# A change to a kernel

A Trainium2 kernel in raw Bass. Each change is traced through the code before it is run; then its result is given, and at the end why.

## The inputs

From the reference program:

~~~python
kernel_name = 'mk_decoder_preln_d1_seqx_r8_5bf762'
~~~

The reference program's inputs, by name, type and shape:

~~~text
x: float32 [32, 128, 128]
ctx_1024: float32 [32, 128, 128]
fside_Bx16xSxS2_0: float32 [32, 16, 128, 128]
fside_SxS2_0: float32 [128, 128]
mask_BxS2_bf0: bool [32, 128]
L0_attn_Wq: float32 [128, 128]
L0_attn_Wk: float32 [128, 128]
L0_attn_Wv: float32 [128, 128]
L0_attn_Wf: float32 [128, 256]
L0_attn_g_norm_w: float32 [32]
L0_attn_Wo: float32 [128, 128]
L0_xattn_Wq: float32 [128, 128]
L0_xattn_bq: float32 [128]
L0_xattn_Wk: float32 [128, 128]
L0_xattn_bk: float32 [128]
L0_xattn_Wv: float32 [128, 128]
L0_xattn_bv: float32 [128]
L0_xattn_Wo: float32 [128, 128]
L0_xattn_bo: float32 [128]
L0_ffn_wi: float32 [512, 128]
L0_ffn_bi: float32 [512]
L0_ffn_wo: float32 [128, 512]
L0_ffn_bo: float32 [128]
L0_ffn_lora_A: float32 [8, 16, 128]
L0_ffn_lora_B: float32 [8, 512, 16]
L0_ffn_gate_w: float32 [8, 128]
L0_ffn_gate_b: float32 [8]
~~~

## The kernel

This version passes the check below. Parts that the changes do not touch are left out, as marked.

~~~python
import concourse.bass as bass
from concourse import mybir
from contextlib import ExitStack
B, T, D = 32, 128, 128
GH, GK, GM = 4, 32, 64
XH, XD = 16, 8
XG = 4
NI = XH // XG
F, E, R = 512, 8, 16
FC = F // 128
PAIRS = B // 2
GROUP = 4
GROUPS = B // GROUP
# ... lines 14 to 27 left out
def decoder(nc, x, ctx_in, fside, amask, kmask, g_wq, g_wk, g_wv, g_wf, g_norm, g_wo,
            x_wq, x_bq, x_wk, x_bk, x_wv, x_bv, x_wo, x_bo,
            wi, bi, wo, bo, lora_a, lora_b, gate_w, gate_b, out):
    fp32, fp32r, u8 = mybir.dt.float32, mybir.dt.float32r, mybir.dt.uint8
    ALU, ACT, AX = mybir.AluOpType, mybir.ActivationFunctionType, mybir.AxisListType
    stack = ExitStack()
    with stack:
        def sb(name, shape, dt=fp32):
            return stack.enter_context(nc.sbuf_tensor(name, shape, dt))
        def sem(name):
            return stack.enter_context(nc.semaphore(name))
        X = sb("X", [128, B, D])
        ident = sb("ident", [128, 128])
        ones = sb("ones", [128, 128])
# ... lines 42 to 49 left out
        g_wo_raw = sb("g_wo_raw", [128, 128])
        g_wo_sb = sb("g_wo_sb", [128, 128])
        g_norm_col = sb("g_norm_col", [128, 1])
# ... lines 53 to 60 left out
        x_wT = sb("x_wT", [128, 4, 128])
        bq_raw = sb("bq_raw", [128, 1])
        bq_col = sb("bq_col", [128, 1])
        bk_col = sb("bk_col", [128, 1])
        bv_col = sb("bv_col", [128, 1])
        bv_wide = sb("bv_wide", [128, 128])
        bo_row = sb("bo_row", [1, 128])
        x_bias = sb("x_bias", [128, 128])
        in_head = sb("in_head", [128, XH])
        k_mask = sb("k_mask", [128, XG])
        half_mask = sb("half_mask", [128, 128])
        amask_sb = sb("amask_sb", [128, 128])
        kmask_sb = sb("kmask_sb", [128, B * 128], u8)
        la_raw = sb("la_raw", [128, 128])
        gw_raw = sb("gw_raw", [E, 128])
        woT = sb("woT", [128, FC, 128])
        laT = sb("laT", [128, 128])
        gwT = sb("gwT", [128, E])
        bi_col = sb("bi_col", [128, FC])
        neg_bi = sb("neg_bi", [128, FC])
        fbo_row = sb("fbo_row", [1, 128])
        twos = sb("twos", [1, 128])
        f_bias = sb("f_bias", [128, 128])
        gb_sb = sb("gb_sb", [128, E])
# ... lines 85 to 91 stand in the diff
        xs = sb("xs", [128, 2, 2, NT], fp32r)
        um = sb("um", [128, 2, 2, 2, NT], fp32r)
        wi_s = sb("wi_s", [128, 2, F], fp32r)
        lb_s = sb("lb_s", [128, 2, F], fp32r)
        SHARED = 20736
        shared = sb("shared", [128, SHARED])
        at = [0]
        def carve(shape):
# ... lines 100 to 102 left out
            part = shared[:, at[0]:at[0] + n]
            at[0] += n
            assert at[0] <= SHARED
            names = "abcde"[:len(shape) - 1]
            if len(names) == 1:
# ... lines 108 to 117 stand in the diff
        s_const = sem("constants_made")
        s_passed = sem("waits_passed")
        s_cstep = sem("constant_step")
        s_wT = sem("weights_transposed")
        s_wcopy = sem("transposed_weights_copied")
# ... lines 123 to 160 stand in the diff
            ins.then_inc(s_cstep, 1)
            pool.wait_ge(s_cstep, pool_steps[0])
        def fill(pool, *tiles):
            for tile, value in tiles:
                pool_step(pool, nc.gpsimd.memset(tile[:], value))
# ... lines 166 to 171 left out
        def setup_identity(pool):
            fill(pool, (minus_half, -0.5), (minus_one, -1.0), (slot_eps, GK * EPS), (eps_tile, EPS), (ident, 0.0))
            keep(pool, ident, ALU.not_equal, 0, [[-1, 128]], 1, other=1.0)
            pool.sem_inc(s_ident, 1)
        def setup_slot_masks(pool):
            fill(pool, (tri_centred, 1.0 / GATE_DIV), (head_mask, 1.0), (mask_a, -float(GK) ** -0.5), (mask_b, -1.0))
            for m in (tri_centred, mask_a, mask_b):
                keep(pool, m, ALU.is_ge, 0, [[1, 128]], -1)
            pool_step(pool, nc.gpsimd.tensor_scalar(tri_centred[0:T // 2, :], tri_centred[0:T // 2, :], -1.0 / GATE_DIV, None,
                                                    ALU.add))
            for g in range(2):
                rows = head_mask[64 * g:64 * g + 64, :]
# ... lines 184 to 189 stand in the diff
            in_block(pool, in_head, XH, XD)
            pool.sem_inc(s_const, 1)
        def turn_weights(pieces):
            for place, weight, unit in pieces:
                last = nc.tensor.transpose(place, weight, unit)
            last.then_inc(s_wT, 1)
        def setup_tensor_0(pe):
            pe.wait_ge(s_xw, XW)
            turn_weights((bank(6)[:, 128 * i:128 * i + 128], x_w_raw[:, i, :], ident[:]) for i in range(4))
# ... lines 199 to 253 stand in the diff
        qbd = carve([128, 2, 2, 2, 128])
        Ep = carve([128, 2, 2, 256])
        sp_ = carve([128, 2, 2, 256])
        spT = carve([128, 2, 2, 2, 128])
        vS = carve([128, 2, 2, 128])
        Am = carve([128, 2 * GH, 128])
        lg = carve([128, 2 * GH, GM])
        mx = carve([128, 2 * GH])
        rs = carve([128, 2, 2 * GH])
        pp = carve([128, 2, 256])
        ppT = carve([128, 2, 2, 2, 128])
        Bm = carve([128, 2 * GH, 128])
        un = carve([128, 2, 256])
        sq = carve([128, 256])
        ss = carve([128, 2 * GH])
        rt = carve([128, 2 * GH])
        rr = carve([128, 2 * GH])
        ss2 = carve([128, 2 * GH])
        on = carve([128, 2 * GH, GK])
# ... lines 273 to 278 left out
        G = {n: sem("g_" + n) for n in (
# ... lines 280 to 283 left out
        def bc(ap, n):
            return ap[:, None, :].broadcast_to([128, n, ap.shape[1]])
        def inner(ap, n):
            return ap[:, :, None].broadcast_to([128, ap.shape[1], n])
        def gsa_tensor(pe, t, par, gate, turn, intra, mix, finish, ahead, weigh=None):
            def x_turned():
# ... lines 290 to 292 left out
                for b in range(2):
                    last = nc.tensor.transpose(bank(2)[:, 128 * b:128 * b + 128], xn[:, b, :], ident[:])
# ... lines 295 to 317 left out
            def s_turned():
# ... lines 319 to 322 left out
                for b in range(2):
                    for c in range(2):
                        i = 2 * b + c
                        last = nc.tensor.transpose(bank(2)[:, 128 * i:128 * i + 128], sp_[:, q, b, 128 * c:128 * c + 128], ident[:])
# ... lines 327 to 337 left out
            def slot_logits():
                p, q = t - 2, par
                need(pe, G["am"], p + 1)
                for b in range(2):
                    for h in range(GH):
# ... lines 343 to 345 left out
            def weights_turned():
# ... lines 347 to 349 left out
                for b in range(2):
                    for c in range(2):
                        i = 2 * b + c
                        last = nc.tensor.transpose(bank(7)[:, 128 * i:128 * i + 128], pp[:, b, 128 * c:128 * c + 128], ident[:])
# ... lines 354 to 366 left out
            def outputs():
# ... lines 368 to 370 left out
                for b in range(2):
                    for h in range(GH):
                        last = nc.tensor.matmul(bank(6)[:, 128 * b + GK * h:128 * b + GK * h + GK], Bm[:, 4 * (h % 2) + 2 * b + h // 2, :],
# ... lines 374 to 419 left out
        def gsa_scalar(act, t, par, gate, turn, intra, mix, finish, ahead, weigh=None):
            def x_turned():
                need(act, G["xTp"], t + 1)
                need(act, G["vp"], t - 1)
                nc.scalar.copy(xT[:, par, :, :], bank(2)[:, 0:256].rearrange("p (b t) -> p b t", b=2)).then_inc(G["xT"], 1)
# ... lines 425 to 452 left out
            def values():
# ... lines 454 to 456 left out
                nc.scalar.copy(vS[:, q, :, :], bank(3)[:, 0:256].rearrange("p (b v) -> p b v", b=2)).then_inc(G["v"], 1)
            def s_turned():
# ... lines 459 to 461 left out
                nc.scalar.copy(spT[:, q, :, :, :].rearrange("p b c t -> p (b c t)"), bank(2)).then_inc(G["sT"], 1)
# ... lines 463 to 465 left out
            def weights_turned():
# ... lines 467 to 469 left out
                nc.scalar.copy(ppT[:, q, :, :, :].rearrange("p b c t -> p (b c t)"), bank(7)).then_inc(G["ppT"], 1)
            def outputs():
# ... lines 472 to 474 left out
                nc.scalar.copy(un[:, q, :], bank(6)[:, 0:256]).then_inc(G["un"], 1)
            def outputs_turned():
# ... lines 477 to 479 left out
                nc.scalar.copy(onT[:].rearrange("p b t -> p (b t)"), bank(2)[:, 0:256]).then_inc(G["onT"], 1)
# ... lines 481 to 508 left out
        def gsa_stats(dve, p):
            need(dve, G["aggr"], 2 * p)
            for b in range(2):
                nc.vector.bn_stats(stats[:, b, :], X[:, 2 * p + b, :]).then_inc(G["stats"], 1)
# ... lines 513 to 516 left out
        def gsa_vector(dve, t, par, gate, turn, intra, mix, finish, ahead, sums=None, squares=None):
            def log_sigmoid():
# ... lines 519 to 522 left out
                nc.vector.scalar_tensor_tensor(LS[:].rearrange("p b n -> p (b n)"),
                                               banks[:, 0:2, :].rearrange("p b n -> p (b n)"), 0.0,
                                               wk[:].rearrange("p b n -> p (b n)"), ALU.min, ALU.subtract).then_inc(G["ls"], 1)
            def silu():
# ... lines 527 to 529 left out
                nc.vector.tensor_tensor(qkT[:, q, :, :, :].rearrange("p w b t -> p (w b t)"), bank(0), sg[:],
                                        ALU.mult).then_inc(G["silu"], 1)
            def slots():
# ... lines 533 to 536 left out
                nc.vector.scalar_tensor_tensor(sp_[:, q, :, :].rearrange("p b m -> p (b m)"),
                                               dec[:].rearrange("p b m -> p (b m)"), 1.0, bank(3),
                                               ALU.subtract, ALU.mult).then_inc(G["s"], 1)
            def causal_attention():
# ... lines 541 to 543 left out
                nc.vector.tensor_tensor(Am[:], banks[:, 4:6, :].rearrange("p a (h t) -> p (a h) t", t=128),
                                        bc(mask_a[:], 2 * GH), ALU.mult).then_inc(G["am"], 1)
            def slot_logits():
# ... lines 547 to 549 left out
                nc.vector.tensor_tensor(lgp, lgp, Ep[:, q, :, :].rearrange("p b (h m) -> p (b h) m", m=GM), ALU.mult).then_inc(G["lgts"], 1)
            def slot_maxima():
# ... lines 552 to 554 left out
                nc.vector.tensor_reduce(mx[:], lgp, AX.X, ALU.max).then_inc(G["mx"], 1)
                need(dve, G["mx"], p + 1)
                need(dve, G["pp"], p)
                nc.vector.tensor_tensor(lg[:], lgp, inner(mx[:], GM), ALU.subtract).then_inc(G["shift"], 1)
            def slot_sums():
                p, q = t - 2, par
                need(dve, G["p"], p + 1)
                nc.vector.tensor_reduce(rs[:, q, :], lg[:], AX.X, ALU.add).then_inc(G["sum"], 1)
            def causal_mix():
# ... lines 564 to 566 left out
                nc.vector.tensor_tensor(Bm[:], banks[:, 6:8, :].rearrange("p a (h t) -> p (a h) t", t=128),
                                        bc(mask_b[:], 2 * GH), ALU.mult).then_inc(G["bm"], 1)
            def mean_squares():
# ... lines 570 to 572 left out
                nc.vector.tensor_reduce(ss[:], sq[:].rearrange("p (h v) -> p h v", v=GK), AX.X, ALU.add).then_inc(G["ss"], 1)
            def add_to_stream():
# ... lines 575 to 577 left out
                nc.vector.tensor_tensor(x1, bank(3)[:, 0:256].rearrange("p (b d) -> p b d", b=2), x1, ALU.add).then_inc(G["x1"], 1)
# ... lines 579 to 601 left out
        def gsa_rstd(pool, p):
# ... lines 603 to 605 left out
            nc.gpsimd.tensor_tensor(lower[:, 0:2], meanvar[:, 0:2, 0], minus_one[:, 0:2], ALU.mult).then_inc(G["lower"], 1)
            nc.gpsimd.tensor_tensor(vareps[:, 0:2], meanvar[:, 0:2, 1], eps_tile[:, 0:2], ALU.add).then_inc(G["vareps"], 1)
# ... lines 608 to 612 left out
            nc.gpsimd.tensor_tensor(neg_mean[:, 0:2], lower[:, 0:2], rstd[:, 0:2], ALU.mult).then_inc(G["neg"], 1)
        def gsa_pool(pool, t, par, gate, turn, intra, mix, finish, ahead, norms=None):
            def heads_apart():
# ... lines 616 to 620 left out
                nc.gpsimd.tensor_tensor(qbd[:, q, :, :, :], queries, heads, ALU.mult).then_inc(G["qbd"], 1)
            def squares():
# ... lines 623 to 625 left out
                nc.gpsimd.tensor_tensor(sq[:], un[:, q, :], un[:, q, :], ALU.mult).then_inc(G["sq"], 1)
            def floors():
# ... lines 628 to 630 left out
                nc.gpsimd.tensor_tensor(rt[:], rs[:, q, :], rs[:, q, :], ALU.mult).then_inc(G["rt"], 1)
                need(pool, G["rt"], p + 1)
                nc.gpsimd.tensor_tensor(rt[:], rt[:], slot_eps[:, 0:2 * GH], ALU.mult).then_inc(G["rt1"], 1)
            def root():
# ... lines 635 to 638 left out
                nc.gpsimd.tensor_tensor(ss2[:], rt[:], ss[:], ALU.add).then_inc(G["rt2"], 1)
                need(pool, G["rt2"], p + 1)
                need(pool, G["on"], p)
                nc.gpsimd.tensor_tensor(rr[:], ss2[:], minus_half[:, 0:2 * GH], ALU.pow).then_inc(G["r"], 1)
            def outputs_normalised():
# ... lines 644 to 646 left out
                nc.gpsimd.tensor_tensor(on[:], un[:, q, :].rearrange("p (h v) -> p h v", v=GK), inner(rr[:], GK),
                                        ALU.mult).then_inc(G["on"], 1)
            def slot_weights():
# ... lines 650 to 652 left out
                nc.gpsimd.tensor_tensor(pp[:].rearrange("p b m -> p (b m)"), lg[:].rearrange("p h m -> p (h m)"),
                                        Ep[:, q, :, :].rearrange("p b m -> p (b m)"), ALU.mult).then_inc(G["pp"], 1)
# ... lines 655 to 668 left out
        def gsa_peeled(tick, t):
            tick(t, t % 2, *(0 <= t - k < PAIRS for k in (0, 1, 2, 3, 4, -1)))
# ... lines 671 to 694 left out
        C = {n: sem("c_" + n) for n in (
            "stats", "aggr", "vareps", "rstd", "xn", "xbias", "Tp", "T", "qkp", "q", "k", "kbd", "cm", "fm",
            "sc", "tt", "ex", "rc", "rx", "Rp", "RT", "pt", "ptD", "ptA", "pv", "oT", "yv", "v", "x2")}
        s_ctx = [sem(f"c_ctx_loaded{i}") for i in range(2)]
        s_fs = [sem(f"c_fside_loaded{i}") for i in range(2)]
# ... lines 700 to 705 left out
        def x_masks(dve, k):
            need(dve, C["fm"], k)
            km = kmask_sb[:, bass.ds(k * T, T)]
            nc.vector.scalar_tensor_tensor(cm[:], km, -3.0e38, half_mask[:], ALU.mult, ALU.add).then_inc(C["cm"], 1)
        def x_biases(pool, k, m, q):
# ... lines 711 to 713 left out
            nc.gpsimd.tensor_tensor(fm[:, q, :, :], fs[:, q, :, :], bc(cm[:], XH), ALU.add).then_inc(C["fm"], 1)
        def x_tensor(pe, m, q, norm, project, scores, attend, finish):
# ... lines 716 to 727 left out
            def inputs_turned():
# ... lines 729 to 735 left out
                nc.tensor.transpose(bank(0)[:, 128:256], ctxb[:, q, :], ident[:]).then_inc(C["Tp"], 1)
            def reciprocals_turned():
                need(pe, C["rx"], n)
                need(pe, C["oT"], n - 1)
                nc.tensor.transpose(bank(7)[:, 0:128], rx[:].rearrange("p h d -> p (h d)"), ident[:]).then_inc(C["Rp"], 1)
            def queries_keys():
                need(pe, C["T"], n + 3)
                nc.tensor.matmul(bank(0)[:, 0:128], x_wT[:, 0, :], xT2[:], start=True, stop=True)
                nc.tensor.matmul(bank(0)[:, 128:256], x_wT[:, 1, :], cT[:, q, :], start=True, stop=True).then_inc(C["qkp"], 1)
# ... lines 745 to 795 left out
        def x_scalar(act, m, q, norm, project, scores, attend, finish):
# ... lines 797 to 804 left out
            def inputs_turned():
# ... lines 806 to 808 left out
                nc.scalar.copy(cT[:, q, :], bank(0)[:, 128:256]).then_inc(C["T"], 1)
            def queries_keys():
                need(act, C["qkp"], n + 3)
                need(act, C["sc"], 4 * n + 4)
                nc.scalar.activation(qx[:, q, :], bank(0)[:, 0:128], ACT.Identity, bias=bq_col[:],
                                     scale=0.5 * float(XD) ** -0.5).then_inc(C["q"], 1)
                need(act, C["kbd"], n + 2)
                nc.scalar.activation(kx[:], bank(0)[:, 128:256], ACT.Identity, bias=bk_col[:]).then_inc(C["k"], 1)
            def reciprocals_turned():
                need(act, C["Rp"], n)
                need(act, C["oT"], n - 1)
                nc.scalar.copy(RT[:], bank(7)[:, 0:128]).then_inc(C["RT"], 1)
            def weights_turned():
                need(act, C["pt"], 4 * n + 4)
                need(act, C["pv"], n - 1)
                nc.scalar.copy(PTs[:, q, 3, :], bank(3)).then_inc(C["ptA"], 1)
# ... lines 825 to 843 left out
        def x_vector(dve, m, q, norm, project, scores, attend, finish):
# ... lines 845 to 864 left out
            def normalise():
                need(dve, C["rstd"], n + 4)
                need(dve, C["Tp"], n + 3)
                nc.vector.tensor_scalar(xn2[:], x_row(m, q, 3), meanvar[:, 0, 0:1], rstd[:, 0:1],
                                        ALU.subtract, ALU.mult).then_inc(C["xn"], 1)
            def outputs():
                need(dve, C["pv"], n)
                need(dve, C["yv"], n + 1)
                nc.vector.tensor_tensor(oTs[:], bank(7)[:, 0:128], RT[:], ALU.mult).then_inc(C["oT"], 1)
# ... lines 874 to 880 left out
            def reciprocals_spread():
                need(dve, C["rc"], n + 1)
                need(dve, C["Rp"], n)
                nc.vector.tensor_copy(rx[:], inner(rc[:], XD)).then_inc(C["rx"], 1)
            def add_to_stream():
                need(dve, C["yv"], n + 2)
                need(dve, C["xbias"], n)
                nc.vector.tensor_tensor(x_row(m, q, -1), bank(0)[:, 0:128], x_row(m, q, -1), ALU.add).then_inc(C["x2"], 1)
            def values():
                need(dve, C["yv"], n + 2)
                need(dve, C["pv"], n)
                dst = vp[:, o, :].rearrange("p (i j w) -> p i j w", i=NI, j=XG)[:, :, :, 0:XD]
                nc.vector.tensor_copy(dst, bank(0)[:, 128:256].rearrange("p (i j d) -> p i j d", i=NI, j=XG)).then_inc(C["v"], 1)
# ... lines 894 to 923 left out
        def x_pool(pool, m, q, norm, project, scores, attend, finish):
            n = 2 * m + q
            def output_bias():
                need(pool, C["xn"], n + 3)
                nc.gpsimd.tensor_tensor(x_row(m, q, 2), x_row(m, q, 2), x_bias[:], ALU.add).then_inc(C["xbias"], 1)
            def roots():
                need(pool, C["aggr"], n + 4)
                need(pool, C["rstd"], n + 3)
                nc.gpsimd.tensor_tensor(vareps[:, 0:1], meanvar[:, 0, 1:2], eps_tile[:, 0:1], ALU.add).then_inc(C["vareps"], 1)
# ... lines 933 to 935 left out
            def keys_apart():
                need(pool, C["k"], n + 3)
                need(pool, C["sc"], 4 * n + 4)
                nc.gpsimd.tensor_tensor(kbd[:, q, :, :], bc(kx[:], XG), inner(k_mask[:], 128), ALU.mult).then_inc(C["kbd"], 1)
# ... lines 940 to 958 left out
        def x_loads(sp):
            def load(m, q):
                n = 2 * m + q
                need(sp, C["Tp"], n - 1)
                sp.dma_start(ctxb[:, q, :], ctx_in[bass.ds(n, 1)].rearrange("o s d -> (o s) d")).then_inc(s_ctx[q], 16)
                need(sp, C["fm"], n - 1)
                bias = fside[bass.ds(n, 1)].rearrange("o h t s -> (o t) h s")
                for half in range(2):
                    rows = slice(64 * half, 64 * half + 64)
                    sp.dma_start(fs[rows, q, :, :], bias[rows, :, :]).then_inc(s_fs[q], 16)
# ... lines 969 to 995 left out
        M = {n: sem("f_" + n) for n in (
# ... lines 997 to 1000 left out
        s_out = [sem(f"stored{i}") for i in range(2)]
        def f_tensor(pe, m, q, norm, route, expert):
# ... lines 1003 to 1016 left out
            def lora_inner():
                need(pe, M["xT"], t + 1)
                nc.tensor.matmul(bank(1), laT[:], xT3[:, q, :], start=True, stop=True).then_inc(M["up"], 1)
# ... lines 1020 to 1032 left out
            def first(c):
# ... lines 1034 to 1037 left out
                product(bank(2 + c % 2), lb_s[:, :, 128 * c:128 * c + 128], um[:, o, 0, :, :], False, True).then_inc(M["i1"], 1)
# ... lines 1039 to 1071 left out
        def f_scalar(act, m, q, norm, route, expert):
            t = 2 * m + q
            p = t - 1
            def relu(c):
                need(act, M["i1"], FC * p + c + 1)
                need(act, M["h"], FC * (p - 1) + c + 1)
                nc.scalar.activation(r1[:, c, :], bank(2 + c % 2), ACT.Relu, bias=bi_col[:, c:c + 1]).then_inc(M["r1"], 1)
            def x_turned():
                need(act, M["Tp"], t + 1)
                need(act, M["x_low"], t - 1)
                nc.scalar.copy(xT3[:, q, :], bank(1)).then_inc(M["xT"], 1)
            def x_high():
                need(act, M["xT"], t + 1)
                need(act, M["i1"], FC * (t - 1))
                nc.scalar.copy(xs[:, q, HIGH, :], xT3[:, q, :]).then_inc(M["x_high"], 1)
            def lora_inner():
                need(act, M["up"], t + 1)
                need(act, M["u_low"], t)
                nc.scalar.copy(uT[:], bank(1)).then_inc(M["uT"], 1)
                need(act, M["uT"], t + 1)
                need(act, M["um"], t)
                nc.scalar.copy(us[:, HIGH, :], uT[:]).then_inc(M["u_high"], 1)
# ... lines 1094 to 1111 left out
        def f_vector(dve, m, q, norm, route, expert):
# ... lines 1113 to 1120 left out
            def statistics():
                need(dve, M["aggr"], GROUP * (t + 1))
                src = x3(1)
                for b in range(GROUP):
                    nc.vector.bn_stats(stats[:, b, :], src[:, b, :]).then_inc(M["stats"], 1)
# ... lines 1126 to 1129 left out
            def normalise():
                need(dve, M["rstd"], t + 2)
                need(dve, M["Tp"], t + 1)
                src = x3(1)
# ... lines 1134 to 1143 left out
            def ranks():
# ... lines 1145 to 1155 left out
                step(nc.vector.tensor_reduce(rank[:], beats[:].rearrange("p b e j -> p (b e) j"), AX.X, ALU.add), "rank")
            def choices():
                need(dve, M["rank"], t + 1)
                need(dve, M["hp"], t)
                wide = inner(rank[:], R)
                h0 = hot[:, 0, :, :].rearrange("p b (e r) -> p (b e) r", r=R)
                h1 = hot[:, 1, :, :].rearrange("p b (e r) -> p (b e) r", r=R)
                step(nc.vector.tensor_scalar(h0, wide, 0.0, None, ALU.is_equal), "hot1")
                nc.vector.scalar_tensor_tensor(h1, wide, 1.0, h0, ALU.is_equal, ALU.subtract).then_inc(M["hot"], 1)
            def gates():
                step(nc.vector.tensor_scalar(top[:], rank[:], 2.0, None, ALU.is_lt), "top")
                step(nc.vector.tensor_tensor(top[:], top[:], ex[:].rearrange("p b e -> p (b e)"), ALU.mult), "et")
                nc.vector.tensor_reduce(num[:], top[:].rearrange("p (b e) -> p b e", e=E), AX.X, ALU.add).then_inc(M["num"], 1)
                step(nc.vector.tensor_reduce(den[:], ex[:], AX.X, ALU.add), "den")
# ... lines 1170 to 1173 left out
                nc.vector.tensor_tensor(vs[:, q, :], num[:], rden[:], ALU.mult).then_inc(M["vs"], 1)
            def chosen_inner():
                need(dve, M["hp"], t + 1)
                need(dve, M["u_low"], t + 1)
                need(dve, M["i2"], FC * (t - 1))
                for w in range(2):
                    for part in (HIGH, LOW):
                        last = nc.vector.tensor_tensor(um[:, q, w, part, :], bank(5 + w), us[:, part, :], ALU.mult)
                last.then_inc(M["um"], 1)
            def hidden(c):
                need(dve, M["i2"], FC * p + c + 1)
                need(dve, M["y"], p)
                nc.vector.scalar_tensor_tensor(hT[:, c, :], bank(2 + c % 2), neg_bi[:, c:c + 1], r1[:, c, :],
                                               ALU.max, ALU.add).then_inc(M["h"], 1)
            def add_to_stream():
# ... lines 1189 to 1192 left out
                for b in range(GROUP):
                    last = nc.vector.scalar_tensor_tensor(y3[:, o, b, :], bank(7)[:, 128 * b:128 * b + 128], vs[:, o, b:b + 1],
                                                          old[:, b, :], ALU.mult, ALU.add)
# ... lines 1196 to 1218 left out
        def f_pool(pool, m, q, norm, route, expert):
            t = 2 * m + q
            def roots():
                need(pool, M["aggr"], GROUP * (t + 2))
                need(pool, M["rstd"], t + 1)
                nc.gpsimd.tensor_tensor(vareps[:], meanvar[:, :, 1], eps_tile[:, 0:GROUP], ALU.add).then_inc(M["vareps"], 1)
# ... lines 1225 to 1227 left out
            def x_low():
                need(pool, M["x_high"], t + 1)
                nc.gpsimd.tensor_tensor(xs[:, q, LOW, :], xT3[:, q, :], xs[:, q, HIGH, :], ALU.subtract).then_inc(M["x_low"], 1)
            def u_low():
                need(pool, M["u_high"], t + 1)
                nc.gpsimd.tensor_tensor(us[:, LOW, :], uT[:], us[:, HIGH, :], ALU.subtract).then_inc(M["u_low"], 1)
            def output_bias():
                need(pool, M["vs"], t + 1)
                need(pool, M["added"], t)
                nc.gpsimd.tensor_tensor(gated_bias[:], bc(f_bias[:], GROUP), inner(vs[:, q, :], 128), ALU.mult).then_inc(M["bias"], 1)
                need(pool, M["bias"], t + 1)
                x3 = X[:, bass.ds(GROUP * t, GROUP), :]
                nc.gpsimd.tensor_tensor(x3, x3, gated_bias[:], ALU.add).then_inc(M["added"], 1)
# ... lines 1241 to 1253 left out
        def f_stores(sp):
            for q in range(2):
                sp.sem_inc(s_out[q], 16)
            with sp.Fori(0, GROUPS // 2, 1) as m:
                for q in range(2):
                    g = 2 * m + q
                    sp.wait_ge(M["out"], g + 1)
                    sp.dma_start(out_d[:, bass.ds(GROUP * g, GROUP), :], y3[:, q, :, :]).then_inc(s_out[q], 16)
            for q in range(2):
                sp.wait_ge(s_out[q], 16 * (GROUPS // 2 + 1))
        blk = stack.enter_context(nc.Block())
        @blk.sync
        def _(sp):
            setup_sync(sp)
            x_loads(sp)
            f_stores(sp)
        @blk.gpsimd
        def _(pool):
            gsa = lambda *a: gsa_pool(pool, *a)
            cross = lambda *a: x_pool(pool, *a)
            experts = lambda *a: f_pool(pool, *a)
            setup_identity(pool)
# ... lines 1276 to 1281 stand in the diff
            x_biases(pool, 0, 0, 0)
            gsa_loop(pool, gsa)
            gsa_peeled(gsa, PAIRS - 2)
            x_biases(pool, 1, 0, 1)
            gsa_peeled(gsa, PAIRS - 1)
            pool.wait_ge(G["xn"], PAIRS)
            x_peeled(cross, -3)
# ... lines 1289 to 1295 stand in the diff
            gsa(PAIRS + 1, 1, False, False, True, True, False, False, False)
            x_peeled(cross, -1)
            gsa(PAIRS + 1, 1, False, False, False, False, False, False, True)
            gsa(PAIRS + 2, 0, False, False, False, True, False, False, False)
# ... lines 1300 to 1303 left out
            for n in range(B - 4, B - 2):
                x_peeled(cross, n)
            pool.wait_ge(C["xn"], B)
            f_peeled(experts, -1)
            for n in range(B - 2, B):
                x_peeled(cross, n)
            f_peeled(experts, 0)
            x_peeled(cross, B)
            f_peeled(experts, 1)
            f_loop(pool, experts)
            for t in range(GROUPS - 2, GROUPS + 1):
                f_peeled(experts, t)
        @blk.scalar
        def _(act):
# ... lines 1318 to 1338 stand in the diff
            x_peeled(cross, -2)
            gsa(PAIRS + 1, 1, False, False, True, True, True, False, False)
            x_peeled(cross, -1)
            gsa(PAIRS + 1, 1, False, False, False, False, False, False, True)
            gsa(PAIRS + 2, 0, False, False, False, True, False, False)
            x_peeled(cross, 0)
            gsa(PAIRS + 2, 0, False, False, False, False, True, False)
            x_peeled(cross, 1)
            gsa_peeled(gsa, PAIRS + 3)
# ... lines 1348 to 1354 stand in the diff
                x_peeled(cross, n)
            f_peeled(experts, 0)
            x_peeled(cross, B)
            f_peeled(experts, 1)
# ... lines 1359 to 1361 left out
        @blk.vector
        def _(dve):
            gsa = lambda *a: gsa_vector(dve, *a)
            cross = lambda *a: x_vector(dve, *a)
# ... lines 1366 to 1380 stand in the diff
            x_masks(dve, 0)
            gsa_loop(dve, gsa)
            x_masks(dve, 1)
            for t in range(PAIRS - 2, PAIRS):
                gsa_peeled(gsa, t)
# ... lines 1386 to 1388 left out
            gsa_peeled(gsa, PAIRS)
# ... lines 1390 to 1397 left out
            gsa_peeled(gsa, PAIRS + 3)
            dve.wait_ge(G["x1"], PAIRS)
            x_loop(dve, cross)
            for n in range(B - 4, B - 2):
                x_peeled(cross, n)
            dve.wait_ge(C["xn"], B)
            dve.wait_ge(C["x2"], 2 * GROUP)
            f_peeled(experts, -1)
            for n in range(B - 2, B):
                x_peeled(cross, n)
            f_peeled(experts, 0)
            x_peeled(cross, B)
            dve.wait_ge(C["x2"], B)
# ... lines 1411 to 1413 left out
                f_peeled(experts, t)
        @blk.tensor
        def _(pe):
            gsa = lambda *a: gsa_tensor(pe, *a)
# ... lines 1418 to 1433 stand in the diff
            gsa_loop(pe, gsa)
            for t in range(PAIRS - 2, PAIRS + 1):
                gsa_peeled(gsa, t)
            pe.wait_ge(G["silu"], PAIRS)
# ... lines 1438 to 1455 left out
            gsa_peeled(gsa, PAIRS + 3)
            pe.wait_ge(G["x1"], PAIRS)
            x_loop(pe, cross)
            for n in range(B - 4, B - 2):
                x_peeled(cross, n)
            f_peeled(experts, -1)
            for n in range(B - 2, B):
                x_peeled(cross, n)
            pe.wait_ge(C["tt"], 4 * B)
            f_peeled(experts, 0)
            x_peeled(cross, B)
            pe.wait_ge(C["x2"], B)
# ... lines 1468 to 1475 left out
def kernel(**inputs):
# ... lines 1477 to 1486 left out
    out = nc.dram_tensor("out_dram", (B, T, D), _mybir.dt.float32, kind="ExternalOutput").ap()
# ... lines 1488 to 1490 left out
~~~

## The check

Each version is built for the chip and then run in the instruction-level simulator with its race detector on. The run must end, and the outputs must be finite and agree with the reference within bounds. A version can fail by a data race, a semaphore race, a deadlock, NaN or inf, wrong values, a read of memory that it has not written, or a refusal by the build. The simulator fills memory that was never written with NaN and refuses most reads of bytes that still belong to an earlier tile.

## Change 1, to the kernel above

~~~diff
--- before.py
+++ after.py
@@ -85,7 +85,7 @@
         before = sb("before", [128, E, E])
         P = sb("c_P", [128, 2, XH, 128])
         spare = P[:].rearrange("p q (n c) t -> p (q n) c t", c=FC)
-        x_w_raw, wi_raw, lb_raw, wo_raw, bi_wide = (spare[:, k, :, :] for k in range(5))
+        x_w_raw, wi_raw, lb_raw, wo_raw, bi_wide, lb_in = (spare[:, k, :, :] for k in range(6))
         HIGH, LOW = 0, 1
         PASSES = ((HIGH, HIGH), (HIGH, LOW), (LOW, HIGH))
         NT = GROUP * 128
@@ -108,10 +108,12 @@
                 return part
             return part.rearrange(f"p ({' '.join(names)}) -> p {' '.join(names)}", **dict(zip(names, shape[1:])))
         banks = stack.enter_context(nc.psum_tensor("banks", [128, 8, 512], fp32))
-        s_x = [sem(f"x_loaded{i}") for i in range(4)]
+        s_x = [sem(f"x_loaded{i}") for i in range(6)]
         s_gw = sem("slot_weights_loaded")
         s_xw = sem("cross_weights_loaded")
         s_fw = sem("expert_weights_loaded")
+        s_lb = sem("lora_b_ordered")
+        s_small = sem("small_weights_loaded")
         s_km = sem("key_mask_loaded")
         s_ident = sem("identity_made")
         s_masks = sem("slot_masks_made")
@@ -123,38 +125,43 @@
         s_dconst = sem("vector_constants_made")
         x_d = x.rearrange("b t d -> t b d")
         out_d = out.rearrange("b t d -> t b d")
-        XC = B // 4
+        X_PARTS = ((0, 2), (2, 4), (4, 8), (8, 16), (16, 24), (24, 32))
         def bank(i):
             return banks[:, i, :]
+        def x_part(sp, i):
+            lo, hi = X_PARTS[i]
+            sp.dma_start(X[:, lo:hi, :], x_d[:, lo:hi, :]).then_inc(s_x[i], 16)
         def setup_sync(sp):
-            sp.dma_start(X[:, 0:XC, :], x_d[:, 0:XC, :]).then_inc(s_x[0], 16)
+            x_part(sp, 0)
             for src, lo in ((g_wq, 0), (g_wk, 128), (g_wf, 256)):
                 sp.dma_start(g_wqkf[:, lo:lo + src.shape[1]], src).then_inc(s_gw, 16)
             sp.dma_start(g_wv_sb[:], g_wv).then_inc(s_gw, 16)
+            x_part(sp, 1)
+            sp.dma_start(wi_raw, wi.rearrange("(c p) d -> p c d", p=128)).then_inc(s_fw, 16)
+            sp.dma_start(lb_in.rearrange("p c k -> p (c k)").rearrange("p (e n) -> p e n", e=E),
+                         lora_b.rearrange("e (p c) r -> p e (c r)", c=FC)).then_inc(s_fw, 16)
+            sp.dma_start(wo_raw, wo.rearrange("d (c f) -> d c f", c=FC)).then_inc(s_fw, 16)
+            sp.dma_start(la_raw[:], lora_a.rearrange("e r d -> (e r) d")).then_inc(s_fw, 16)
+            sp.dma_start(gw_raw[:], gate_w).then_inc(s_fw, 16)
+            for c in range(FC):
+                sp.dma_start(bi_col[:, c:c + 1], bi[c * 128:(c + 1) * 128, None]).then_inc(s_small, 16)
+            sp.dma_start(fbo_row[:], bo[None, :]).then_inc(s_small, 16)
+            sp.dma_start(gb_sb[:], gate_b[None, :].broadcast_to([128, E])).then_inc(s_small, 16)
+            x_part(sp, 2)
             sp.dma_start(g_wo_raw[:], g_wo).then_inc(s_gw, 16)
             for h in range(GH):
                 sp.dma_start(g_norm_col[GK * h:GK * h + GK, :], g_norm[:, None]).then_inc(s_gw, 16)
+            for i in range(3, 6):
+                x_part(sp, i)
+            sp.dma_start(kmask_sb[:], kmask.rearrange("b s -> (b s)")[None, :].broadcast_to([128, B * 128])).then_inc(s_km, 16)
+        def setup_loads(act):
             for i, w in enumerate((x_wq, x_wk, x_wv, x_wo)):
-                sp.dma_start(x_w_raw[:, i, :], w).then_inc(s_xw, 16)
+                act.dma_start(x_w_raw[:, i, :], w).then_inc(s_xw, 16)
             for dst, src in ((bq_raw, x_bq), (bk_col, x_bk), (bv_col, x_bv)):
-                sp.dma_start(dst[:], src[:, None]).then_inc(s_xw, 16)
-            sp.dma_start(bo_row[:], x_bo[None, :]).then_inc(s_xw, 16)
-            sp.dma_start(amask_sb[:], amask).then_inc(s_xw, 16)
-            sp.dma_start(wi_raw, wi.rearrange("(c p) d -> p c d", p=128)).then_inc(s_fw, 16)
-            sp.dma_start(wo_raw, wo.rearrange("d (c f) -> d c f", c=FC)).then_inc(s_fw, 16)
-            for c in range(FC):
-                sp.dma_start(lb_raw[:, c, :].rearrange("p (e r) -> p e r", r=R),
-                             lora_b[:, c * 128:(c + 1) * 128, :].rearrange("e p r -> p e r")).then_inc(s_fw, 16)
-            sp.dma_start(la_raw[:], lora_a.rearrange("e r d -> (e r) d")).then_inc(s_fw, 16)
-            sp.dma_start(gw_raw[:], gate_w).then_inc(s_fw, 16)
-            for c in range(FC):
-                sp.dma_start(bi_col[:, c:c + 1], bi[c * 128:(c + 1) * 128, None]).then_inc(s_fw, 16)
-            sp.dma_start(fbo_row[:], bo[None, :]).then_inc(s_fw, 16)
-            sp.dma_start(gb_sb[:], gate_b[None, :].broadcast_to([128, E])).then_inc(s_fw, 16)
-            for c in range(1, 4):
-                sp.dma_start(X[:, c * XC:(c + 1) * XC, :], x_d[:, c * XC:(c + 1) * XC, :]).then_inc(s_x[c], 16)
-            sp.dma_start(kmask_sb[:], kmask.rearrange("b s -> (b s)")[None, :].broadcast_to([128, B * 128])).then_inc(s_km, 16)
-        GW, XW, FW = 16 * 9, 16 * 9, 16 * (2 + FC + 2 + FC + 2)
+                act.dma_start(dst[:], src[:, None]).then_inc(s_xw, 16)
+            act.dma_start(bo_row[:], x_bo[None, :]).then_inc(s_xw, 16)
+            act.dma_start(amask_sb[:], amask).then_inc(s_xw, 16)
+        GW_FIRST, GW, XW, FW, SMALL = 16 * 4, 16 * 9, 16 * 9, 16 * 5, 16 * (FC + 2)
         pool_steps = [0]
         def pool_step(pool, ins):
             pool_steps[0] += 1
@@ -184,6 +191,10 @@
                 keep(pool, rows, ALU.is_ge, 0, [[-GK, 2]], 1)
                 keep(pool, rows, ALU.is_ge, GK - 1, [[GK, 2]], -1)
             pool.sem_inc(s_masks, 1)
+        def setup_lora(pool):
+            pool.wait_ge(s_fw, FW)
+            nc.gpsimd.tensor_copy(lb_raw.rearrange("p c (e r) -> p c e r", r=R),
+                                  lb_in.rearrange("p c k -> p (c k)").rearrange("p (e c r) -> p c e r", e=E, c=FC)).then_inc(s_lb, 1)
         def setup_constants(pool):
             fill(pool, (ones, 1.0), (twos, 2.0), (vp, 0.0), (in_head, 1.0), (before, 1.0))
             keep(pool, before, ALU.is_gt, 0, [[1, E], [-1, E]], 0)
@@ -199,55 +210,54 @@
         def setup_tensor_1(pe):
             pe.wait_ge(s_fw, FW)
             turn_weights((bank(7)[:, 128 * c:128 * c + 128], wi_raw[:, c, :], ident[:]) for c in range(FC))
-            pe.wait_ge(s_wcopy, 1)
-            turn_weights((bank(6)[:, 128 * c:128 * c + 128], wo_raw[:, c, :], ident[:]) for c in range(FC))
-            turn_weights((bank(4)[:, 128 * c:128 * c + 128], lb_raw[:, c, :], ident[:]) for c in range(FC))
-            turn_weights(((bank(5)[:, 0:128], la_raw[:], ident[:]), (bank(5)[:, 128:128 + E], gw_raw[:], ident[0:E, 0:E])))
+            turn_weights(((bank(3)[:, 0:128], la_raw[:], ident[:]), (bank(3)[:, 128:128 + E], gw_raw[:], ident[0:E, 0:E])))
+            turn_weights((bank(5)[:, 128 * c:128 * c + 128], wo_raw[:, c, :], ident[:]) for c in range(FC))
+            pe.wait_ge(s_lb, 1)
+            places = bank(4).rearrange("k (p c) -> k c p", c=FC)
+            turn_weights((places[:, c, :], lb_raw[:, c, :], ident[:]) for c in range(FC))
         def setup_tensor_2(pe):
             pe.wait_ge(s_const, 1)
-            pe.wait_ge(s_wcopy, 3)
-            pe.wait_ge(s_dconst, 3)
+            pe.wait_ge(s_wcopy, 4)
+            pe.wait_ge(s_dconst, 2)
+            pe.wait_ge(s_small, SMALL)
             nc.tensor.matmul(bank(6)[:, 0:128], bv_wide[:], x_wT[:, 3, :], start=True, stop=False)
             nc.tensor.matmul(bank(6)[:, 0:128], ones[0:1, :], bo_row[:], start=False, stop=True)
             for c in range(FC):
                 nc.tensor.matmul(bank(6)[:, 128:256], bi_wide[:, c, :], woT[:, c, :], start=(c == 0), stop=False)
             nc.tensor.matmul(bank(6)[:, 128:256], twos[:], fbo_row[:], start=False, stop=True).then_inc(s_wT, 1)
-        def setup_scalar_0(act):
-            act.wait_ge(s_wT, 1)
-            nc.scalar.copy(x_wT[:].rearrange("p i d -> p (i d)"), bank(6)).then_inc(s_wcopy, 1)
-        def setup_scalar_1(act):
-            act.wait_ge(s_wT, 2)
-            nc.scalar.copy(wi_s[:, HIGH, :], bank(7)).then_inc(s_wcopy, 1)
-            act.wait_ge(s_wT, 3)
-            nc.scalar.copy(woT[:].rearrange("p i d -> p (i d)"), bank(6)).then_inc(s_wcopy, 1)
-            act.wait_ge(s_wT, 4)
-            nc.scalar.copy(lb_s[:, HIGH, :], bank(4)).then_inc(s_wcopy, 1)
-            act.wait_ge(s_wT, 5)
-            nc.scalar.copy(laT[:], bank(5)[:, 0:128])
-            nc.scalar.copy(gwT[:], bank(5)[:, 128:128 + E]).then_inc(s_wcopy, 1)
-        def setup_scalar_2(act):
-            act.wait_ge(s_wT, 6)
-            nc.scalar.copy(x_bias[:], bank(6)[:, 0:128])
-            nc.scalar.copy(f_bias[:], bank(6)[:, 128:256]).then_inc(s_wcopy, 1)
-        def setup_vector(dve):
+        def setup_vector_0(dve):
+            dve.wait_ge(s_xw, XW)
+            nc.vector.tensor_scalar(half_mask[:], amask_sb[:], 0.5, None, ALU.mult)
+            nc.vector.tensor_scalar(bq_col[:], bq_raw[:], 0.5 * float(XD) ** -0.5, None, ALU.mult)
+            nc.vector.tensor_copy(bv_wide[:], bv_col[:].broadcast_to([128, 128])).then_inc(s_dconst, 1)
+            dve.wait_ge(s_small, SMALL)
+            nc.vector.tensor_scalar(neg_bi[:], bi_col[:], -1.0, None, ALU.mult)
+            nc.vector.tensor_copy(bi_wide, bi_col[:, :, None].broadcast_to([128, FC, 128])).then_inc(s_dconst, 1)
+            dve.wait_ge(s_wT, 1)
+            nc.vector.tensor_copy(x_wT[:].rearrange("p i d -> p (i d)"), bank(6)).then_inc(s_wcopy, 1)
+            dve.wait_ge(s_wT, 2)
+            nc.vector.tensor_copy(wi_s[:, HIGH, :], bank(7)).then_inc(s_wcopy, 1)
+            dve.wait_ge(s_wT, 3)
+            nc.vector.tensor_copy(laT[:], bank(3)[:, 0:128])
+            nc.vector.tensor_copy(gwT[:], bank(3)[:, 128:128 + E]).then_inc(s_wcopy, 1)
+        def setup_vector_1(dve):
+            dve.wait_ge(s_wT, 4)
+            nc.vector.tensor_copy(woT[:].rearrange("p i d -> p (i d)"), bank(5)).then_inc(s_wcopy, 1)
+            dve.wait_ge(s_wT, 5)
+            nc.vector.tensor_copy(lb_s[:, HIGH, :], bank(4)).then_inc(s_wcopy, 1)
+            dve.wait_ge(s_wcopy, 2)
+            nc.vector.tensor_tensor(wi_s[:, LOW, :], bank(7), wi_s[:, HIGH, :], ALU.subtract).then_inc(s_dconst, 1)
+            dve.wait_ge(s_wcopy, 5)
+            nc.vector.tensor_tensor(lb_s[:, LOW, :], bank(4), lb_s[:, HIGH, :], ALU.subtract).then_inc(s_dconst, 1)
             dve.wait_ge(s_const, 1)
             dve.wait_ge(s_gw, GW)
+            nc.vector.tensor_reduce(k_mask[:], in_head[:].rearrange("p (i j) -> p j i", j=XG), AX.X, ALU.add)
             nc.vector.tensor_scalar(g_wo_sb[:], g_wo_raw[:], g_norm_col[:], float(GK) ** 0.5, ALU.mult,
                                     ALU.mult).then_inc(s_dconst, 1)
-            dve.wait_ge(s_xw, XW)
-            nc.vector.tensor_reduce(k_mask[:], in_head[:].rearrange("p (i j) -> p j i", j=XG), AX.X, ALU.add)
-            nc.vector.tensor_scalar(half_mask[:], amask_sb[:], 0.5, None, ALU.mult)
-            nc.vector.tensor_scalar(bq_col[:], bq_raw[:], 0.5 * float(XD) ** -0.5, None, ALU.mult)
-            nc.vector.tensor_scalar(bv_wide[:], ones[:], bv_col[:], None, ALU.mult).then_inc(s_dconst, 1)
-            dve.wait_ge(s_fw, FW)
-            nc.vector.tensor_scalar(neg_bi[:], bi_col[:], -1.0, None, ALU.mult)
-            for c in range(FC):
-                last = nc.vector.tensor_scalar(bi_wide[:, c, :], ones[:], bi_col[:, c:c + 1], None, ALU.mult)
-            last.then_inc(s_dconst, 1)
-            dve.wait_ge(s_wcopy, 2)
-            nc.vector.tensor_tensor(wi_s[:, LOW, :], bank(7), wi_s[:, HIGH, :], ALU.subtract).then_inc(s_dconst, 1)
-            dve.wait_ge(s_wcopy, 4)
-            nc.vector.tensor_tensor(lb_s[:, LOW, :], bank(4), lb_s[:, HIGH, :], ALU.subtract).then_inc(s_dconst, 1)
+        def setup_vector_2(dve):
+            dve.wait_ge(s_wT, 6)
+            nc.vector.tensor_copy(x_bias[:], bank(6)[:, 0:128])
+            nc.vector.tensor_copy(f_bias[:], bank(6)[:, 128:256]).then_inc(s_wcopy, 1)
         xn = carve([128, 2, 128])
         xT = carve([128, 2, 2, 128])
         qkT = carve([128, 2, 2, 2, 128])
@@ -1276,6 +1286,7 @@
             gsa_rstd(pool, 0)
             setup_slot_masks(pool)
             gsa_peeled(gsa, 0)
+            setup_lora(pool)
             setup_constants(pool)
             for t in range(1, 6):
                 gsa_peeled(gsa, t)
@@ -1289,7 +1300,7 @@
             gsa_peeled(gsa, PAIRS)
             pool.wait_ge(s_xw, XW)
             pool.wait_ge(s_wcopy, 6)
-            pool.wait_ge(s_dconst, 2)
+            pool.wait_ge(s_dconst, 5)
             pool.wait_ge(G["s"], PAIRS)
             pool.wait_ge(G["silu"], PAIRS)
             x_peeled(cross, -2)
@@ -1318,21 +1329,18 @@
             gsa = lambda *a: gsa_scalar(act, *a)
             cross = lambda *a: x_scalar(act, *a)
             experts = lambda *a: f_scalar(act, *a)
+            setup_loads(act)
             nc.scalar.preload_act_table_set("natural_log_exp_and_others")
             gsa_normalise(act, 0)
-            gsa_peeled(gsa, 0)
-            setup_scalar_0(act)
-            gsa_peeled(gsa, 1)
-            setup_scalar_1(act)
+            for t in range(0, 2):
+                gsa_peeled(gsa, t)
             act.wait_ge(s_const, 1)
-            gsa_peeled(gsa, 2)
-            setup_scalar_2(act)
-            for t in range(3, 6):
+            for t in range(2, 6):
                 gsa_peeled(gsa, t)
             gsa_loop(act, gsa)
             for t in range(PAIRS - 2, PAIRS + 1):
                 gsa_peeled(gsa, t)
-            act.wait_ge(s_dconst, 2)
+            act.wait_ge(s_dconst, 5)
             act.wait_ge(s_xw, XW)
             act.wait_ge(G["s"], PAIRS)
             act.wait_ge(G["silu"], PAIRS)
@@ -1348,7 +1356,7 @@
             x_loop(act, cross)
             for n in range(B - 4, B - 2):
                 x_peeled(cross, n)
-            act.wait_ge(s_fw, FW)
+            act.wait_ge(s_small, SMALL)
             act.wait_ge(G["x1"], PAIRS)
             f_peeled(experts, -1)
             for n in range(B - 2, B):
@@ -1366,15 +1374,21 @@
             experts = lambda *a: f_vector(dve, *a)
             dve.wait_ge(s_x[0], 16)
             gsa_stats(dve, 0)
-            gsa_peeled(gsa, 0)
+            dve.wait_ge(s_x[1], 16)
+            gsa(0, 0, False, False, False, False, False, True)
+            setup_vector_0(dve)
+            gsa(0, 0, True, False, False, False, False, False)
             dve.wait_ge(s_masks, 1)
-            gsa_peeled(gsa, 1)
-            setup_vector(dve)
+            dve.wait_ge(s_x[2], 16)
+            gsa(1, 1, False, True, False, False, False, True)
+            setup_vector_1(dve)
+            gsa(1, 1, True, False, False, False, False, False)
+            setup_vector_2(dve)
             gsa_peeled(gsa, 2)
-            dve.wait_ge(s_x[1], 16)
+            dve.wait_ge(s_x[3], 16)
             gsa_peeled(gsa, 3)
-            dve.wait_ge(s_x[2], 16)
-            dve.wait_ge(s_x[3], 16)
+            dve.wait_ge(s_x[4], 16)
+            dve.wait_ge(s_x[5], 16)
             for t in range(4, 6):
                 gsa_peeled(gsa, t)
             dve.wait_ge(s_km, 16)
@@ -1418,16 +1432,17 @@
             cross = lambda *a: x_tensor(pe, *a)
             experts = lambda *a: f_tensor(pe, *a)
             pe.wait_ge(s_ident, 1)
-            pe.wait_ge(s_gw, GW)
+            pe.wait_ge(s_gw, GW_FIRST)
             gsa_peeled(gsa, 0)
             setup_tensor_0(pe)
+            setup_tensor_1(pe)
             pe.wait_ge(s_masks, 1)
+            pe.wait_ge(s_wcopy, 3)
             gsa_peeled(gsa, 1)
-            setup_tensor_1(pe)
+            setup_tensor_2(pe)
             pe.wait_ge(s_wcopy, 5)
             pe.wait_ge(s_dconst, 5)
             gsa_peeled(gsa, 2)
-            setup_tensor_2(pe)
             pe.wait_ge(s_wcopy, 6)
             for t in range(3, 6):
                 gsa_peeled(gsa, t)
~~~

### Trace

1. The hunks, in order.
 - `spare` gains a sixth slice, `lb_in`.
 - `s_x` grows to 6 semaphores; `s_lb` and `s_small` are new.
 - X is loaded in six parts. Loads are reordered on sync, and the cross weights move to the scalar queue (`setup_loads`). The constants become GW_FIRST=64, GW=144, XW=144, FW=80, SMALL=96.
 - `setup_lora` on gpsimd permutes `lb_in` into `lb_raw` and raises `s_lb`.
 - `setup_tensor_1` uses banks 7, 3, 5, 4; `setup_tensor_2` has new waits.
 - The scalar setup copies move to vector (`setup_vector_0/1/2`), with `s_wcopy` and `s_dconst` renumbered.
 - The engine blocks interleave these with split `gsa` ticks; later waits become `s_dconst` 5 and `s_small`.

2. Space and shapes. `P` is [128, 2, 16, 128]; with c=FC=4, n is 4, so `(q n)` has 8 slices of [4, 128]. `range(6)` fits. `lb_in` is slice 5, in the q=1 half. P is written by cross attention only later, after setup. No SBUF is added.

3. DMA counts.
 - `s_gw`: wq, wk, wf, wv make 4, so 64 = GW_FIRST. Then g_wo and 4 norm pieces make 9, so 144 = GW.
 - Could GW_FIRST be met by another mix? `g_wo_raw` is issued on the same queue with no wait, and its increments go to the same `s_gw`. A wait for 64 out of a final 144 can be met by engine increments of the fifth to ninth DMA while one of the first four is unfinished. The Trainium skill's DMA page warns of exactly this: when DMAs in flight share a semaphore, a threshold can pass on a later DMA's early completions, and completion is not FIFO per issuing engine.
 - `pe.wait_ge(s_gw, GW_FIRST)` is an intermediate threshold. In the old code `pe.wait_ge(s_gw, GW)` was the full total, 9 DMAs, and so was vector's.
 - Is there a wait on sync between the first four and `g_wo_raw`? The printed `setup_sync` has none: `x_part(sp, 1)`, five `s_fw` loads, six `s_small` loads, `x_part(sp, 2)`, then `sp.dma_start(g_wo_raw[:], g_wo).then_inc(s_gw, 16)`. Nothing orders the two groups.

4. Does the code elsewhere use intermediate thresholds on a DMA semaphore with several in flight? `s_ctx[q]` and `s_fs[q]` are split by parity, `s_out` is split by q, and `s_x` has one semaphore per part: a design that avoids partial counts. `s_fs[q]` takes two halves per load, and the next load to the same q sits behind `need(sp, C["fm"], n - 1)`. So the passing code keeps every wait at a value that only complete sets can reach; GW_FIRST is the one that departs from it.

5. The other sums. `s_fw`: wi, lb, wo, la, gw make 5, so 80. `s_small`: four bi columns, bo and gate_b make 6, so 96. `s_xw`: 4 weights, 3 biases, bo_row, amask make 9, so 144, all on scalar. Each is waited only at its total. These close.

6. LoRA layout. Source `lora_b` is [E, F, R] with 512 = (p c), c=4, so row 4p+c; the destination per p is e by (c r), 64 elements contiguous, E·64=512 in all. `setup_lora` writes `lb_raw[p, c, e*16+r]`. Transposing slice c gives [k, p], placed in `bank(4).rearrange("k (p c) -> k c p")[:, c, :]`, column 4p+c, the F index. The stride is 4 fp32 elements within a 2 KiB bank, legal for an fp32 transpose. Before, column 128c+p also held F in order. Values agree. Pool reads `lb_in` after `s_fw` 80, its full total.

7. PE order: tick 0, then `setup_tensor_0` (bank 6, s_wT 1), `setup_tensor_1` (bank 7 → 2, bank 3 → 3, bank 5 → 4, bank 4 → 5). Tick 0 has only gate-side work: with t=0 the flags are gate true, turn/intra/mix/finish false, ahead true. Banks 0 and 1 serve silu and log_sigmoid, bank 2 the turned x and bank 3 the values (`vS` copies `bank(3)[:, 0:256]`, though under which flag is left out). PE writes `bank(3)[:, 0:136]` after tick 0; whether scalar reads bank 3 in tick 0, and before it, lies in left-out lines. Before tick 1, `pe.wait_ge(s_wcopy, 3)` ensures vector has emptied bank 3. Banks 5 and 4 are waited on only at `s_wcopy` 5 and `s_dconst` 5 before tick 2, where causal attention in `banks[:, 4:6, :]` may begin; tick 1 has intra false (1-2<0).

8. `setup_tensor_2` runs after tick 1 and writes bank 6 after `s_wcopy` 4, so `x_wT` (copy 1) and `woT` (copy 4) are in. `s_dconst` 2 covers `bv_wide` and `bi_wide`, both raised first in `setup_vector_0`. `s_const` covers `ones` and `twos`; `bo_row` is under `s_xw`, which `setup_tensor_0` waited for. `bi_wide` no longer reads `ones`. This closes.

9. Vector copies. wT 1 → copy 1, wT 2 → copy 2, wT 3 → 3, wT 4 → 4, wT 5 → 5, and `s_dconst` 3, 4, 5 from wi_s LOW, lb_s LOW and g_wo_sb. `tensor_reduce` of `in_head` sits before g_wo_sb's increment, after `s_const`. Pool's waits at dconst 5 cover `k_mask`, now written before the fifth increment on the in-order vector queue. `laT` lacks its own increment but `gwT` follows on the same engine.

10. Deadlock trial. Vector in `setup_vector_0` waits wT 3, which needs PE past tick 0, before vector runs the gate part of tick 0 (`gsa(0, 0, True, ...)`). PE's tick 0 must not itself wait for vector's silu of tick 0; its gate part needs xn and xT, from scalar. In the passing code the gate work of one tick is read by vector's `log_sigmoid` in that tick, and PE's later `need(pe, G["am"], p + 1)` belongs to later flags. Vector's `setup_vector_1` needs wT 5, which needs `s_lb` from pool after pool's tick 0; pool's tick-0 `heads_apart` depends on turn, false at t=0, and the ahead part needs vector's stats, done before setup. In `setup_vector_1`, `s_const` needs only pool's `setup_constants`, ahead of pool's tick 1. PE at tick 1 needs wcopy 3, already raised. In tick 1 the turn part on vector precedes `setup_vector_1`; part of its inputs comes from PE's tick 1, behind only wcopy 3. No cycle shows.

11. X parts. gsa_stats(0) needs rows 0–1 = part 0; ahead at t=0 reads rows 2–3 = part 1; t=1 and 2 read rows 4–7 = part 2; t=3 reads 8–9 = part 3. Parts 4 and 5 precede t=4. This closes.

12. Weighing. The moves of rows, banks and copies hold on the printed lines. The one wait that different increments can meet is `pe.wait_ge(s_gw, GW_FIRST)`: 64 of 144, with five more unordered DMAs on `s_gw`. It would surface as a semaphore race, since the detector judges the ordering and not the lucky timing; a data race on `g_wqkf` is the consequence. The forecast is a failure by semaphore race, with the left-out bank 3 order as a lesser doubt.

Verdict before the run: it fails with a semaphore race (chance of passing: 14 in 100).

### Result

The version failed with a semaphore race.

~~~text
SemaphoreRace: SP (I-70) increments semaphore 106:slot_weights_loaded from 64 to 80 and is not ordered after PE (I-3601)'s wait for it >= 64, which can be met by SP (I-53) (incremented it to 16), SP (I-54) (incremented it to 32), SP (I-55) (incremented it to 48), SP (I-56) (incremented it to 64) and also by SP (I-54) (incremented it to 32), SP (I-55) (incremented it to 48), SP (I-56) (incremented it to 64) and this update: on hardware the wait may pass after either.
~~~

## Trying a fix

Step 3 found it: PE's `pe.wait_ge(s_gw, GW_FIRST)` is the wait for 64, I-53 to I-56 are the four loads it needs, and I-70 is the `g_wo_raw` load reaching 80. The five later loads need a separate semaphore, so that both waits stand at full totals.

~~~diff
--- before.py
+++ after.py
@@ -111,4 +111,5 @@
         s_x = [sem(f"x_loaded{i}") for i in range(6)]
         s_gw = sem("slot_weights_loaded")
+        s_gout = sem("slot_output_weights_loaded")
         s_xw = sem("cross_weights_loaded")
         s_fw = sem("expert_weights_loaded")
@@ -149,7 +150,7 @@
             sp.dma_start(gb_sb[:], gate_b[None, :].broadcast_to([128, E])).then_inc(s_small, 16)
             x_part(sp, 2)
-            sp.dma_start(g_wo_raw[:], g_wo).then_inc(s_gw, 16)
+            sp.dma_start(g_wo_raw[:], g_wo).then_inc(s_gout, 16)
             for h in range(GH):
-                sp.dma_start(g_norm_col[GK * h:GK * h + GK, :], g_norm[:, None]).then_inc(s_gw, 16)
+                sp.dma_start(g_norm_col[GK * h:GK * h + GK, :], g_norm[:, None]).then_inc(s_gout, 16)
             for i in range(3, 6):
                 x_part(sp, i)
@@ -162,5 +163,5 @@
             act.dma_start(bo_row[:], x_bo[None, :]).then_inc(s_xw, 16)
             act.dma_start(amask_sb[:], amask).then_inc(s_xw, 16)
-        GW_FIRST, GW, XW, FW, SMALL = 16 * 4, 16 * 9, 16 * 9, 16 * 5, 16 * (FC + 2)
+        GW, GOUT, XW, FW, SMALL = 16 * 4, 16 * 5, 16 * 9, 16 * 5, 16 * (FC + 2)
         pool_steps = [0]
         def pool_step(pool, ins):
@@ -251,5 +252,5 @@
             nc.vector.tensor_tensor(lb_s[:, LOW, :], bank(4), lb_s[:, HIGH, :], ALU.subtract).then_inc(s_dconst, 1)
             dve.wait_ge(s_const, 1)
-            dve.wait_ge(s_gw, GW)
+            dve.wait_ge(s_gout, GOUT)
             nc.vector.tensor_reduce(k_mask[:], in_head[:].rearrange("p (i j) -> p j i", j=XG), AX.X, ALU.add)
             nc.vector.tensor_scalar(g_wo_sb[:], g_wo_raw[:], g_norm_col[:], float(GK) ** 0.5, ALU.mult,
@@ -1433,5 +1434,5 @@
             experts = lambda *a: f_tensor(pe, *a)
             pe.wait_ge(s_ident, 1)
-            pe.wait_ge(s_gw, GW_FIRST)
+            pe.wait_ge(s_gw, GW)
             gsa_peeled(gsa, 0)
             setup_tensor_0(pe)
~~~

`s_gw` now ends at 64 with the four loads PE reads, and `s_gout` ends at 80 with `g_wo_raw` and the four norm pieces that vector reads, so no later increment can stand in for a missing one. One more semaphore is taken. The other printed DMA waits of the setup stand at totals. The main doubt is a hidden fault, likely around bank 3 or the split ticks, whose waits are left out. Chance of passing: 82 in 100.

The patched version passed the check.

The pass confirms that the `g_wo_raw` and norm loads on `s_gw` were the fault, and that no further fault shows in the simulator; the patched version was not run on a chip. The patch cures the fault: both waits stand at full totals and PE still starts after its four loads. It costs one more semaphore and gives up no part of the change. The printed code shows no other place to mend.

## Why change 1 failed

The rule is that a wait for at least a count says which DMAs have landed only if no other increment can fill it. A later increment is safe when it is ordered after the wait, or after the increments that the wait counted; here it was neither. The Trainium skill's DMA page gives the mechanism. Before the change, PE's wait on this semaphore stood at its total.

On a chip, PE could read slot weights that have not landed, so harm is possible by that page; not run.

The trace in hindsight. Step 3 decided it, with the right wait, DMAs and rule. False on the side:
- Step 7, banks 5 and 4 "are waited on only at `s_wcopy` 5 and `s_dconst` 5": bank 5's copy is the fourth, already awaited by `pe.wait_ge(s_wcopy, 4)` in `setup_tensor_2`.
- Step 10, "`s_const` needs only pool's `setup_constants`": `setup_lora(pool)` stands before it and waits for `s_fw`.
- Step 10, PE's tick 1 "behind only wcopy 3": `s_lb` and `s_masks` are waited for first too.

Step 4's "keeps every wait" and step 12's "The one wait" go beyond the print, since waits on `s_ctx` and `s_fs` are left out. Steps 7 and 10 rest on left-out gate lines. The patched version's pass settles bank 3 and the deadlock doubt for the simulator.

To carry over. When a wait on a DMA semaphore stands below its total, check whether later DMAs on that semaphore may already be in flight; unless something orders them after the wait, or after the loads that the wait counts, the count does not say which loads have landed.
